# A change to a kernel

A Trainium2 kernel in raw Bass. Each change is traced through the code before it is run; then its result is given, and at the end why.

## The inputs

From the reference program:

~~~python
kernel_name = 'mk_adj_preln_d1_adj_128_b05fe6'
_drawn_inputs = setup_inputs
def setup_inputs(seed: int = 0):
    np.random.seed(seed)
    _w = jnp.asarray
    def _rec_inputs():
        import jax
        import jax.numpy as jnp
        _gk = jax.random.key(seed)
        x = -0.000929 + 1 * jax.random.normal(jax.random.fold_in(_gk, 1), (8192, 128), jnp.float32)
        _a = jax.random.bernoulli(jax.random.fold_in(_gk, 2), 0.000488281, (8192, 8192))
        _a = jnp.logical_or(_a, jnp.swapaxes(_a, -1, -2))
        _a = jnp.logical_or(_a, jnp.eye(8192, dtype=bool))
        adj = _a.astype(jnp.int32)
        return x, adj
    x, adj = _rec_inputs()
    def _L0_gnn_setup():
        import jax, jax.numpy as jnp
        import numpy as np
        N = 8192
        IN_F = 128
        OUT_F = 128
        ALPHA = 0.2
        NEG_INF = -9000000000000000.0
        key = jax.random.key(seed)
        k1, k2, k3, k4 = jax.random.split(key, 4)
        h = jax.random.normal(k1, (N, IN_F), dtype=jnp.float32)
        adj = jax.random.randint(k2, (N, N), 0, 2, dtype=jnp.int32)
        W = jax.random.normal(k3, (IN_F, OUT_F), dtype=jnp.float32) * (1.0 / np.sqrt(IN_F))
        limit = 1.414 * np.sqrt(6.0 / (2 * OUT_F + 1))
        a = jax.random.uniform(k4, (2 * OUT_F, 1), dtype=jnp.float32, minval=-limit, maxval=limit)
        return {'h': h, 'adj': adj, 'W': W, 'a': a}
    _L0_gnn_all = _L0_gnn_setup()
    _L0_gnn_in = {k: v for k, v in _L0_gnn_all.items() if k in ('W', 'a', )}
    del _L0_gnn_all
    return {
        "x": x,
        "adj": adj,
        "L0_gnn_W": _L0_gnn_in["W"],
        "L0_gnn_a": _L0_gnn_in["a"],
    }
def setup_inputs(seed=0):
    import zlib
    import numpy as np
    out = dict(_drawn_inputs(seed))
    spreads = {}
    factors = {}
    for name, (base, spread) in spreads.items():
        noise = np.random.default_rng([zlib.crc32(name.encode()), seed]).standard_normal(out[name].shape)
        drawn = base * np.exp(spread * noise) if base else spread * noise
        out[name] = jnp.asarray(drawn.astype(out[name].dtype))
    for name, factor in factors.items():
        out[name] = (out[name] * factor).astype(out[name].dtype)
    return out
~~~

## The kernel

This version passes the check below. Parts that the changes do not touch are left out, as marked.

~~~python
from contextlib import ExitStack
import concourse.bass as bass
from concourse import mybir
ALU = mybir.AluOpType
ACT = mybir.ActivationFunctionType
AX_X = mybir.AxisListType.X
F32 = mybir.dt.float32
BF16 = mybir.dt.bfloat16
I32 = mybir.dt.int32
U8 = mybir.dt.uint8
P = 128
SLOPE = 0.2
MASKED = -9000000000000000.0
LN_EPS = 1e-5
SAFE_SPREAD = 45.0
TINY = 2.0 ** -98
QUAD = 4
SQ = 32
RUN = 256
WORDS = RUN // QUAD
WB = WORDS // SQ
CHUNK = 4 * RUN
STEPS = CHUNK // P
BAND = CHUNK
TILES = BAND // P
UNIT = BAND // 2
BLOCKS = UNIT // SQ
RAW_SLOTS = 4
GATE_SLOTS = 2
WT_SLOTS = 4
GROUP = QUAD
BANK_TILES = 3
def graph_attention(nc, x, adj, w, a, out):
    N, F = x.shape
    NT = N // P
    BANDS = N // BAND
    CHUNKS = N // CHUNK
    UNITS = 2 * CHUNKS
    GROUPS = NT // GROUP
    FD = F + 1
    FE = F + 2
    PAIR = 2 * STEPS
    PAIRS = CHUNKS // 2
    BAND_STEPS = NT
    GATHER = QUAD
    EARLY = 2
    NORM = float(F) ** 0.5
    assert F == P and BANDS % 2 == 0 and BANDS == CHUNKS and UNITS % RAW_SLOTS == 0 and STEPS % WT_SLOTS == 0
    assert STEPS == 2 * GROUP and TILES == WB * QUAD
    r_rows = nc.dram_tensor("r_rows", (NT, P), F32).ap()
    with ExitStack() as ctx:
        def sb(name, shape, dt=F32):
            return ctx.enter_context(nc.sbuf_tensor(name, shape, dt))
        def sem(name):
            return ctx.enter_context(nc.semaphore(name))
        raw = sb("raw", [P, RAW_SLOTS, BLOCKS, RUN], I32)
        gate = sb("gate", [P, GATE_SLOTS, BLOCKS, RUN], U8)
# ... lines 58 to 80 left out
        mean = sb("mean", [P, NT])
# ... lines 82 to 86 left out
        late_total = sb("late_total", [P, STEPS])
# ... lines 88 to 105 left out
        ps = ctx.enter_context(nc.psum_tensor("ps", [P, 8, 512], F32))
        acc = [ps[:, 3 * k:3 * k + 3, 0:BANK_TILES * FE].rearrange("p b (t f) -> p b t f", f=FE) for k in range(2)]
        zps = [ps[:, 1:3, :], ps[:, 5:7, :]]
        def xt_bank(g):
            return 0 if g < 2 * EARLY and g % 2 else 7
        def product_banks(g):
            return ps[:, 3 + 2 * (g % 2):5 + 2 * (g % 2), 0:2 * FE]
        w_in, a_in = sem("w_in"), sem("a_in")
        x_in = [sem(f"x_in{k}") for k in range(CHUNKS)]
        raw_in = [sem(f"raw_in{k}") for k in range(RAW_SLOTS)]
# ... lines 116 to 124 left out
        late_ready, seed_ready = sem("late_ready"), sem("seed_ready")
        norm_ready, xn_act, xn_pool = sem("norm_ready"), sem("xn_act"), sem("xn_pool")
        xt_ready, ht_ready = sem("xt_ready"), sem("ht_ready")
        wh_done, d_ready, wh_ready = sem("wh_done"), sem("d_ready"), sem("wh_ready")
        hmean_ready, mwh_done, mean_rows_ready = sem("hmean_ready"), sem("mwh_done"), sem("mean_rows_ready")
        z_ready, z_turned, r_ready, rt_ready = sem("z_ready"), sem("z_turned"), sem("r_ready"), sem("rt_ready")
        first_gates, first_turned = sem("first_gates"), sem("first_turned")
        gate_ready, turned_ready = sem("gate_ready"), sem("turned_ready")
        weights_ready, weights_used = sem("weights_ready"), sem("weights_used")
        rden_ready, sums_taken = sem("rden_ready"), sem("sums_taken")
        elu_chain, out_ready = sem("elu_chain"), sem("out_ready")
        last_sums, last_exp, last_chain, last_ready = sem("last_sums"), sem("last_exp"), sem("last_chain"), sem("last_ready")
        g_diag, g_spread = sem("g_diag"), sem("g_spread")
# ... lines 138 to 155 left out
        def load_x(eng, k, group):
            part = slice(group * SQ, (group + 1) * SQ)
            eng.dma_start(xs[part, k * STEPS:(k + 1) * STEPS, :].rearrange("p (w b) f -> p w (b f)", b=QUAD),
                          x_runs[group, k]).then_inc(x_in[k], 16)
        def load_unit(eng, band, unit, groups):
            chunk, half = unit // 2, unit % 2
            slot = unit % RAW_SLOTS
            for group in groups:
                first = chunk * CHUNK + group * RUN
                rows = adj_runs[half][:, :, bass.ds(band, 1), :, first:first + RUN]
                eng.dma_start(raw[group * SQ:(group + 1) * SQ, slot, :, :].rearrange("p (b q) j -> p b q j", q=4),
                              rows.rearrange("x b k q j -> x b (k q) j")).then_inc(raw_in[slot], 16)
        def store_band(eng, band, groups, signal):
            for group in groups:
                part = slice(group * SQ, (group + 1) * SQ)
                rows = out_runs[group][:, bass.ds(band, 1), :, :].rearrange("y k w c -> y (k w) c")
                eng.dma_start(rows, obuf[part, :].rearrange("p (w c) -> p w c", w=WB)).then_inc(signal, 16)
        def safe(eng):
            eng.wait_ge(flag_ready, 1)
            return eng.value_load(flag[0:1, 0:1], min_val=0, max_val=1) == 1
        block = ctx.enter_context(nc.Block())
        @block.sync
        def _(sp):
            sp.dma_start(wext[:, 0:F], w).then_inc(w_in, 16)
            for k in range(2):
                sp.dma_start(a21[:, 1 - k:2 - k], a[k * F:(k + 1) * F, :]).then_inc(a_in, 16)
            for k in range(EARLY):
                for group in (0, 1):
                    load_x(sp, k, group)
            for group in range(4):
                load_x(sp, EARLY, group)
            for u in range(2):
                load_unit(sp, 0, u, (0, 1))
            for u in range(2, RAW_SLOTS):
                for group in range(4):
                    load_x(sp, EARLY + u - 1, group)
                load_unit(sp, 0, u, (0, 1))
            for k in range(EARLY + RAW_SLOTS - 1, CHUNKS):
                for group in range(4):
                    load_x(sp, k, group)
            def safe_path():
                def band_of_loads(band, half, rows=True):
                    for u in range(UNITS):
                        sp.wait_ge(gate_ready, band * UNITS + (u - RAW_SLOTS + 1))
                        load_unit(sp, band, u, (0, 1))
                        if u == UNITS - 4 and rows:
                            sp.wait_ge(r_stored, 16)
                            sp.wait_ge(weights_ready, band * BAND_STEPS + 1)
                            sp.dma_start(rbc[:, 1 - half, :], r_runs[bass.ds(band + 1, 1), :].to_broadcast([P, BAND]))\
                                .then_inc(r_in, 16)
                        if u == UNITS - 1:
                            sp.wait_ge(out_ready, band)
                            store_band(sp, band - 1, range(4), out_done)
                for u in range(RAW_SLOTS, UNITS):
                    sp.wait_ge(gate_ready, u - RAW_SLOTS + 1)
                    load_unit(sp, 0, u, (0, 1))
                band_of_loads(1, 1)
                with sp.Fori(1, BANDS // 2 - 1) as pair:
                    for half in range(2):
                        band_of_loads(pair * 2 + half, half)
                band_of_loads(BANDS - 2, 0)
                band_of_loads(BANDS - 1, 1, rows=False)
                for h in range(2):
                    sp.wait_ge(last_ready, h + 1)
                    for group in (0, 1):
                        part = slice(group * SQ, (group + 1) * SQ)
                        sp.dma_start(out_runs[group][:, BANDS - 1, h, :], obuf[part, h * UNIT:(h + 1) * UNIT])\
                            .then_inc(out_done, 16)
                sp.wait_ge(out_done, (BANDS - 1) * 64 + 128)
# ... lines 225 to 242 left out
        def _(pool):
            links = [0]
            def link(ins):
                links[0] += 1
                ins.then_inc(pool_chain, 1)
                pool.wait_ge(pool_chain, links[0])
            link(nc.gpsimd.memset(identf[:, :], 0.0))
            nc.gpsimd.affine_select(out=identf[:, :], in_=identf[:, :], compare_op=ALU.not_equal, fill=1.0,
                                    base=0, pattern=[[-1, P]], channel_multiplier=1).then_inc(consts, 1)
            nc.gpsimd.memset(ones[:, :], 1.0).then_inc(consts, 1)
            nc.gpsimd.memset(tiny[:, :], TINY).then_inc(consts, 1)
            nc.gpsimd.memset(mean_rows[:, :, :], 0.0).then_inc(consts, 1)
            def normalise(n, odd):
                row = [P, GROUP, F]
                t = slice((2 * n + odd) * GROUP, (2 * n + odd + 1) * GROUP)
                to = xn[n % 2][:, odd * GROUP:(odd + 1) * GROUP, :]
                link(nc.gpsimd.tensor_tensor(to, xs[:, t, :], mean[:, t].unsqueeze(2).to_broadcast(row), ALU.subtract))
                nc.gpsimd.tensor_tensor(to, to, scale[:, t].unsqueeze(2).to_broadcast(row), ALU.mult).then_inc(xn_pool, 1)
            for n in range(EARLY):
                pool.wait_ge(norm_ready, n + 1)
                normalise(n, 1)
            pool.wait_ge(norm_ready, EARLY + 1)
            pool.wait_ge(xt_ready, 2)
            normalise(EARLY, 0)
            normalise(EARLY, 1)
            def late_variances(n):
                pool.wait_ge(stats_done, 2 * n + 2)
                part = slice(n * STEPS, (n + 1) * STEPS)
                even, odd = stats[:, part, 0:3], stats[:, part, 3:6]
                nc.gpsimd.tensor_tensor(late_dif[:, :], even[:, :, 1], odd[:, :, 1], ALU.subtract)
                nc.gpsimd.tensor_tensor(late_var[:, :], even[:, :, 2], odd[:, :, 2], ALU.add)
                link(nc.gpsimd.tensor_tensor(late_total[:, :], even[:, :, 1], odd[:, :, 1], ALU.add))
                link(nc.gpsimd.tensor_tensor(late_dif[:, :], late_dif[:, :], late_dif[:, :], ALU.mult))
                link(nc.gpsimd.tensor_scalar(late_dif[:, :], late_dif[:, :], F / 4, F * LN_EPS, ALU.mult, ALU.add))
                nc.gpsimd.tensor_tensor(late_var[:, :], late_var[:, :], late_dif[:, :], ALU.add).then_inc(late_ready, 1)
                r = scale[:, part]
                pool.wait_ge(seed_ready, n - EARLY)
                for k in range(3):
                    of = seed[:, :].bitcast(F32) if k == 0 else r
                    link(nc.gpsimd.tensor_tensor(root[:, :], of, of, ALU.mult))
                    link(nc.gpsimd.tensor_tensor(root[:, :], root[:, :], late_var[:, :], ALU.mult))
                    link(nc.gpsimd.tensor_scalar(root[:, :], root[:, :], -0.5, 1.5, ALU.mult, ALU.add))
                    link(nc.gpsimd.tensor_tensor(r, of, root[:, :], ALU.mult))
                link(nc.gpsimd.tensor_tensor(root[:, :], late_total[:, :], r, ALU.mult))
                link(nc.gpsimd.tensor_scalar(shift[:, part], root[:, :], -0.5, None, ALU.mult))
                pool.sem_inc(norm_ready, 1)
            for n in range(EARLY + 1, CHUNKS):
                late_variances(n)
            base = links[0]
            def general_path():
                LINKS = 3
                pool.sem_inc(g_hacc_free, 2)
                def finish_tile(k, t):
# ... lines 296 to 298 left out
                    def chained(ins):
                        done[0] += 1
                        ins.then_inc(pool_chain, 1)
                        pool.wait_ge(pool_chain, tile * LINKS + (base + done[0]))
                    pool.wait_ge(g_rden, tile + 1)
                    chained(nc.gpsimd.tensor_tensor(g_hp, g_hacc[half][:, 0:F], rden[:, half, 0, 0:1].to_broadcast([P, F]),
                                                    ALU.mult))
                    pool.sem_inc(g_hacc_free, 1)
                    nc.gpsimd.tensor_scalar(g_n, g_hp, 0.0, None, ALU.min).then_inc(g_neg, 1)
                    chained(nc.gpsimd.tensor_scalar(g_hp, g_hp, 0.0, -1.0, ALU.max, ALU.add))
                    if not isinstance(k, int) or t >= 2:
                        pool.wait_ge(g_stored[half], k * (TILES // 2 * 64) + t // 2 * 64)
                    chained(nc.gpsimd.tensor_tensor(
                        g_o[half], g_hp, xs[:, bass.ds(tile, 1), :].rearrange("p t f -> p (t f)"), ALU.add))
# ... lines 313 to 325 left out
                for half in range(2):
                    pool.wait_ge(g_stored[half], NT // 2 * 64)
            with pool.If(safe(pool)):
                pool.nop()
            with pool.Else():
                general_path()
                pool.nop()
            pool.nop()
        @block.scalar
        def _(act):
            for k in range(EARLY):
                for group in (2, 3):
                    load_x(act, k, group)
            for u in range(2):
                load_unit(act, 0, u, (2, 3))
            def normalise(n, odd):
                if odd == 0:
                    act.wait_ge(norm_ready, n + 1)
                    if n >= 2:
                        act.wait_ge(xt_ready, 2 * n - 2)
                for u in range(GROUP):
                    t = (2 * n + odd) * GROUP + u
                    ins = nc.scalar.activation(xn[n % 2][:, odd * GROUP + u, :], xs[:, t, :], ACT.Identity,
                                               bias=shift[:, t:t + 1], scale=scale[:, t:t + 1])
                ins.then_inc(xn_act, 1)
            def relu(g):
                act.wait_ge(xt_ready, g + 1)
                if g >= 2:
                    act.wait_ge(wh_done, g - 1)
                nc.scalar.activation(ht[:, g % 2, :], ps[:, xt_bank(g), :], ACT.Relu, scale=NORM,
                                     accum_out=hsum[:, g:g + 1]).then_inc(ht_ready, 1)
            def pairs(columns):
                return columns.rearrange("p (b t) -> p b t", b=2)
            def source_factors(g):
                act.wait_ge(wh_done, g + 1)
                act.wait_ge(bias_ready, 1)
                tiles = slice(g * GROUP, (g + 1) * GROUP)
                s2 = product_banks(g)[:, :, F::FE]
                nc.scalar.activation(pairs(wh[:, tiles, F]), s2, ACT.Exp, bias=bias[:, 0:1], scale=SLOPE)
                nc.scalar.activation(pairs(beta[:, tiles]), s2, ACT.Exp, bias=bias[:, 1:2], scale=1.0 - SLOPE)\
                    .then_inc(d_ready, 1)
            def deviations(n):
                act.wait_ge(var_ready, n + 1)
                part = slice(n * STEPS, (n + 1) * STEPS)
                nc.scalar.activation(scale[:, part], var[:, :], ACT.Sqrt).then_inc(std_ready, 1)
            deviations(0)
            act.wait_ge(norms_done, 1)
            nc.scalar.activation(bound[:, :], ps[:, 1, 0:2], ACT.Sqrt, scale=float(F)).then_inc(bound_ready, 1)
            normalise(0, 0)
            deviations(1)
            relu(0)
            relu(1)
            deviations(2)
            normalise(1, 0)
            def safe_path():
                def form_gates(band, u):
                    turn = u // RAW_SLOTS + 1
                    act.wait_ge(raw_in[u % RAW_SLOTS], band * (UNITS // RAW_SLOTS * 64) + turn * 64)
                    if not isinstance(band, int) or band * UNITS + u >= GATE_SLOTS:
                        act.wait_ge(turned_ready, band * UNITS + (u - GATE_SLOTS + 1))
                    nc.scalar.activation(gate[:, u % GATE_SLOTS, :, :], raw[:, u % RAW_SLOTS, :, :], ACT.Sign)\
                        .then_inc(gate_ready, 1)
                def load_next(band, u):
                    act.wait_ge(gate_ready, band * UNITS + (u + 1))
                    ahead = u + RAW_SLOTS
                    load_unit(act, band + ahead // UNITS, ahead % UNITS, (2, 3))
                def exp_rows(band):
                    act.wait_ge(z_turned, band + 1)
                    nc.scalar.activation(rbc[:, band, :].rearrange("p (b i) -> p b i", b=2), zps[band], ACT.Exp,
                                         scale=SLOPE - 1.0).then_inc(r_ready, 1)
                def store_rows():
                    act.wait_ge(z_turned, 3)
                    nc.scalar.activation(rt[0:NT, :], ps[0:NT, 6, 0:P], ACT.Exp, scale=SLOPE - 1.0).then_inc(rt_ready, 1)
                    act.wait_ge(rt_ready, 1)
                    act.dma_start(r_rows, rt[0:NT, :]).then_inc(r_stored, 16)
# ... lines 401 to 404 left out
                    for t in range(TILES):
                        rows, columns = slice(t * F, (t + 1) * F), acc[half][:, t // BANK_TILES, t % BANK_TILES, 0:F]
                        by = rden[:, half, t // BANK_TILES, t % BANK_TILES:t % BANK_TILES + 1]
                        nc.scalar.activation(hbuf[:, rows], columns, ACT.Copy, scale=by)
                        ins = nc.scalar.activation(ebuf[:, rows], columns, ACT.Exp, scale=by)
                    ins.then_inc(sums_taken, 1)
                def first_band():
                    source_factors(0)
                    source_factors(1)
                    load_unit(act, 0, 2, (2, 3))
                    relu(2)
                    relu(3)
                    source_factors(2)
                    exp_rows(0)
                    source_factors(3)
                    form_gates(0, 0)
                    load_unit(act, 0, 3, (2, 3))
                    act.wait_ge(raw_in[1], 64)
                    for k in range(WB):
                        words = slice(k * P, (k + 1) * P)
                        nc.scalar.activation(gate[:, 1, :, words], raw[:, 1, :, words], ACT.Sign)\
                            .then_inc(gate_ready if k == WB - 1 else first_gates, 1)
                    relu(4)
                    for u in range(2):
                        load_next(0, u)
                    for u in range(2, UNITS):
                        form_gates(0, u)
                        n = u // 2 + 1
                        if u % 2 == 1 and 5 <= u <= 13:
                            normalise(n, 0)
                            normalise(n, 1)
                        if u == 4:
                            exp_rows(1)
                        if u % 2 == 0 and 6 <= u <= 14:
                            relu(2 * (u // 2))
                        if u % 2 == 1 and 5 <= u <= 15:
                            relu(2 * (u // 2) + 1)
                        if u % 2 == 0 and 6 <= u <= 14:
                            source_factors(2 * (u // 2 - 1))
                            source_factors(2 * (u // 2 - 1) + 1)
                        load_next(0, u)
                def band_of_gates(band, half, last=False):
                    for u in range(UNITS):
                        form_gates(band, u)
                        if isinstance(band, int) and band == 1:
                            if u == 0:
                                source_factors(GROUPS - 2)
                                source_factors(GROUPS - 1)
                            if u == 3:
                                store_rows()
                        if u + RAW_SLOTS < UNITS or not last:
                            load_next(band, u)
                        if u == 6:
                            take_sums(band - 1, 1 - half)
# ... lines 459 to 505 left out
        def _(dve):
            links = [0]
            def link(ins):
                links[0] += 1
                ins.then_inc(dve_chain, 1)
                dve.wait_ge(dve_chain, links[0])
            def statistics(n, part):
                dve.wait_ge(x_in[n], 64)
                for u in range(part * GROUP, (part + 1) * GROUP):
                    t = n * STEPS + u
                    ins = nc.vector.bn_stats(stats[:, t, :], xs[:, t, :])
                ins.then_inc(stats_done, 1)
            def variances(n):
                dve.wait_ge(stats_done, 2 * n + 2)
                part = slice(n * STEPS, (n + 1) * STEPS)
                even, odd = stats[:, part, 0:3], stats[:, part, 3:6]
                nc.vector.tensor_tensor(dif[:, :], even[:, :, 1], odd[:, :, 1], ALU.subtract)
                nc.vector.tensor_tensor(var[:, :], even[:, :, 2], odd[:, :, 2], ALU.add)
                link(nc.vector.tensor_tensor(total[:, :], even[:, :, 1], odd[:, :, 1], ALU.add))
                nc.vector.tensor_scalar(mean[:, part], total[:, :], 0.5, None, ALU.mult)
                link(nc.vector.scalar_tensor_tensor(dif[:, :], dif[:, :], F / 4, dif[:, :], ALU.mult, ALU.mult))
                nc.vector.scalar_tensor_tensor(var[:, :], var[:, :], F * LN_EPS, dif[:, :], ALU.add, ALU.add)\
                    .then_inc(var_ready, 1)
            def deviations(n):
                part = slice(n * STEPS, (n + 1) * STEPS)
                dve.wait_ge(std_ready, n + 1)
                link(nc.vector.reciprocal(scale[:, part], scale[:, part]))
                link(nc.vector.scalar_tensor_tensor(shift[:, part], total[:, :], -0.5, scale[:, part], ALU.mult, ALU.mult))
                dve.sem_inc(norm_ready, 1)
            def seeds(n):
                dve.wait_ge(late_ready, n - EARLY)
                link(nc.vector.tensor_scalar(seed[:, :], late_var[:, :].bitcast(I32), 1, None, ALU.arith_shift_right))
                nc.vector.tensor_scalar(seed[:, :], seed[:, :], -1, 0x5F3759DF, ALU.mult, ALU.add).then_inc(seed_ready, 1)
            dve.wait_ge(wt_turned, 1)
            nc.vector.tensor_copy(wt[:, :], ps[:, 4, 0:P]).then_inc(wt_ready, 1)
            for part in range(2):
                statistics(0, part)
# ... lines 543 to 547 left out
            nc.vector.scalar_tensor_tensor(squares[:, 0:1], v, 0.0, v, ALU.max, ALU.mult)
            nc.vector.scalar_tensor_tensor(squares[:, 1:2], v, 0.0, v, ALU.min, ALU.mult).then_inc(squares_ready, 1)
            deviations(0)
            for part in range(2):
                statistics(1, part)
            variances(1)
            dve.wait_ge(bound_ready, 1)
            nc.vector.tensor_scalar(bias[:, 0:1], bound[:, 0:1], -SLOPE, None, ALU.mult)
            nc.vector.tensor_scalar(bias[:, 1:2], bound[:, 0:1], SLOPE - 1.0, None, ALU.mult).then_inc(bias_ready, 1)
            link(nc.vector.tensor_tensor(spread[:, :], bound[:, 0:1], bound[:, 1:2], ALU.add))
            nc.vector.tensor_scalar(flag[:, :], spread[:, :], SAFE_SPREAD, None, ALU.is_le).then_inc(flag_ready, 1)
            deviations(1)
            for part in range(2):
                statistics(2, part)
            variances(2)
            deviations(2)
            common = links[0]
            def safe_path():
                def take_products(g):
                    dve.wait_ge(d_ready, g + 1)
                    tiles = slice(g * GROUP, (g + 1) * GROUP)
                    source = product_banks(g).rearrange("p b (t f) -> p b t f", f=FE)
                    to = wh[:, tiles, :].rearrange("p (b t) f -> p b t f", b=2)
                    nc.vector.tensor_tensor(to[:, :, :, 0:F], source[:, :, :, 0:F],
                                            to[:, :, :, F:FD].to_broadcast([P, 2, 2, F]), ALU.mult)
                    nc.vector.tensor_copy(to[:, :, :, FD], source[:, :, :, FD]).then_inc(wh_ready, 1)
                def z_of_tiles(first, count, groups):
                    dve.wait_ge(wh_ready, groups)
                    part = slice(first, first + count)
                    nc.vector.tensor_scalar(zcol[:, part], wh[:, part, FD], bound[:, 0:1], 0.0, ALU.add, ALU.max)\
                        .then_inc(z_ready, 1)
# ... lines 579 to 597 left out
                                          piece[:, 2, :].unsqueeze(1).to_broadcast([P, BANK_TILES, F]))
                    nc.vector.tensor_copy(mean_rows[:, :, F], identf[:, 0:1].to_broadcast([P, BANK_TILES]))\
                        .then_inc(mean_rows_ready, 1)
                def turn_unit(slot, chunk, half):
                    words = gate[:, slot, :, :].bitcast(I32).rearrange("p k (w y) -> p w k y", w=WB)
                    return nc.vector.transpose(turned[:, chunk, :, half * UNIT:(half + 1) * UNIT], words)
                def turn_first(k):
                    dve.wait_ge(gate_ready if k == WB - 1 else first_gates, 2 if k == WB - 1 else 1)
                    words = gate[:, 1, :, :].bitcast(I32).rearrange("p k (w y) -> p w k y", w=WB)[:, k]
                    nc.vector.transpose(turned[:, 0, k, UNIT:2 * UNIT], words)\
                        .then_inc(turned_ready if k == WB - 1 else first_turned, 1)
                def weigh(band, half, jt, v, chunk):
                    dve.wait_ge(weights_used, band * BAND_STEPS + (jt + 1))
                    nc.vector.scalar_tensor_tensor(
                        weights[:, v % WT_SLOTS, :], rbc[:, half, :], beta[:, bass.ds(jt, 1)],
                        turned_bytes[:, chunk, v // QUAD, :, v % QUAD], ALU.max, ALU.mult)\
                        .then_inc(weights_ready, 1)
                def steps(band, half, pair, first=False, last=False):
                    for u in range(PAIR):
                        chunk, v = u // STEPS, u % STEPS
                        if v == 0:
                            dve.wait_ge(turned_ready, band * UNITS + pair * 4 + (2 * chunk + 2))
                        weigh(band, half, pair * PAIR + u, v, chunk)
                        if v in (3, 6) and not (last and chunk == 1):
                            ahead = 2 * chunk + 1 + v // 3
                            dve.wait_ge(gate_ready, band * UNITS + pair * 4 + (ahead + 1))
                            turn_unit(ahead % GATE_SLOTS, 1 - chunk, v // 3 - 1).then_inc(turned_ready, 1)
                        if isinstance(pair, int):
                            if (pair, u) == (0, 5):
# ... lines 627 to 633 left out
                def reciprocals(band, half):
                    dve.wait_ge(weights_used, band * BAND_STEPS + (BAND_STEPS + WT_SLOTS))
                    nc.vector.reciprocal(rden[:, half, :, :], acc[half][:, :, :, F]).then_inc(rden_ready, 1)
# ... lines 637 to 650 left out
                def first_band():
                    dve.wait_ge(r_ready, 1)
                    for c in range(CHUNKS):
                        for s in range(STEPS):
                            if c == 0 and s == 0:
                                dve.wait_ge(turned_ready, 1)
                                dve.wait_ge(first_turned, 1)
                            elif s == 0 or (c, s) == (0, QUAD):
                                dve.wait_ge(turned_ready, 2 * c + 2)
                            weigh(0, 0, c * STEPS + s, s, c % 2)
                            if (c, s) == (0, 1):
                                turn_first(1)
                            if s in (3, 6):
                                ahead = 2 * c + 1 + s // 3
                                dve.wait_ge(gate_ready, ahead + 1)
                                turn_unit(ahead % GATE_SLOTS, 1 - c % 2, s // 3 - 1).then_inc(turned_ready, 1)
                            n = c + EARLY + 1
                            if n < CHUNKS and s < 2:
                                statistics(n, s)
                            if n < CHUNKS and s == 4:
                                seeds(n)
                            if EARLY <= c + 1 < CHUNKS and s in (5, 6):
                                take_products(2 * (c + 1) + s - 5)
                            if (c, s) == (CHUNKS - 2, 2):
                                sum_of_rows()
                            if (c, s) == (CHUNKS - 2, 7):
                                z_of_tiles(2 * TILES, NT - 2 * TILES, GROUPS)
                            if (c, s) == (CHUNKS - 1, 2):
                                mean_in_pieces()
                def band_of_weights(band, half, last=False):
                    if isinstance(band, int) and band == 1:
                        dve.wait_ge(r_ready, 2)
                    else:
                        dve.wait_ge(r_in, (band - 1) * 16)
# ... lines 685 to 711 left out
                        residual = xs[:, band * TILES + h * QUAD:band * TILES + (h + 1) * QUAD, :]
                        nc.vector.tensor_tensor(obuf[:, c], ebuf[:, c], residual.rearrange("p t f -> p (t f)"), ALU.add)\
                            .then_inc(last_ready, 1)
                take_products(0)
                take_products(1)
                z_of_tiles(0, TILES, 2)
                take_products(2)
                take_products(3)
                z_of_tiles(TILES, TILES, 4)
                dve.wait_ge(gate_ready, 1)
                turn_unit(0, 0, 0).then_inc(turned_ready, 1)
                turn_first(0)
                first_band()
                band_of_weights(1, 1)
                with dve.Fori(1, BANDS // 2 - 1) as pair:
                    for half in range(2):
# ... lines 728 to 731 left out
            def general_path():
                links[0] = common
                def take_products(g):
                    dve.wait_ge(wh_done, g + 1)
                    tiles = slice(g * GROUP, (g + 1) * GROUP)
                    nc.vector.tensor_copy(wh[:, tiles, :].rearrange("p (b t) f -> p b (t f)", b=2), product_banks(g))\
                        .then_inc(wh_ready, 1)
                for n in range(CHUNKS):
                    if n > EARLY:
                        for part in range(2):
                            statistics(n, part)
                        seeds(n)
                    for g in (2 * n, 2 * n + 1):
                        take_products(g)
                dve.wait_ge(wh_ready, GROUPS)
                row = [P, GROUP, P]
                eye = identf[:, :].unsqueeze(1).to_broadcast(row)
                dve.sem_inc(g_adj_free, 1)
                for k in range(2, RAW_SLOTS):
                    dve.wait_ge(raw_in[k], 64)
                here = links[0]
                with dve.Fori(0, GROUPS) as g:
                    nc.vector.tensor_tensor(g_eyes,
                                            wh[:, bass.ds(g * GROUP, GROUP), F:FD].to_broadcast(row),
                                            eye, ALU.mult).then_inc(g_diag, 1)
                    dve.wait_ge(g_spread, g + 1)
                    nc.vector.tensor_copy(s2_all[:, bass.ds(g * GROUP * P, GROUP * P)], ps[:, 4, :])\
# ... lines 759 to 763 left out
                TILE_LINKS = 5
                def tile_of_rows(tile, half):
                    def chained(k, ins):
                        ins.then_inc(dve_chain, 1)
                        dve.wait_ge(dve_chain, tile * TILE_LINKS + (start + k))
# ... lines 769 to 805 left out
        def _(pe):
# ... lines 807 to 814 left out
            def turn(g):
                n, odd = g // 2, g % 2
                if n < EARLY:
                    pe.wait_ge(xn_pool if odd else xn_act, n + 1)
                elif n == EARLY:
                    pe.wait_ge(xn_pool, EARLY + odd + 1)
                else:
                    pe.wait_ge(xn_act, EARLY + 2 * (n - EARLY - 1) + odd + 1)
                if g >= 2:
                    pe.wait_ge(ht_ready, g - 1 if g < 2 * EARLY else g)
                for u in range(GROUP):
                    ins = nc.tensor.transpose(ps[:, xt_bank(g), u * P:(u + 1) * P],
                                              xn[g // 2 % 2][:, g % 2 * GROUP + u, :], identf[:, :])
                ins.then_inc(xt_ready, 1)
            def products(g):
                pe.wait_ge(wa_ready, 1)
                pe.wait_ge(ht_ready, g + 1)
                if g >= 2:
                    pe.wait_ge(wh_ready, g - 1)
                for u in range(GROUP):
                    ins = nc.tensor.matmul(product_banks(g)[:, u // 2, u % 2 * FE:(u % 2 + 1) * FE],
                                           ht[:, g % 2, u * P:(u + 1) * P], wext[:, :], start=True, stop=True)
                ins.then_inc(wh_done, 1)
            turn(0)
            turn(1)
            def safe_path():
                def turn_z(band):
                    pe.wait_ge(z_ready, band + 1)
                    for t in range(TILES):
                        tile = band * TILES + t
                        ins = nc.tensor.transpose(zps[band][:, t // 4, t % 4 * P:(t % 4 + 1) * P],
                                                  zcol[:, tile:tile + 1].to_broadcast([P, P]), identf[:, :])
                    ins.then_inc(z_turned, 1)
                def turn_all_z():
                    pe.wait_ge(z_ready, 3)
                    nc.tensor.transpose(ps[0:NT, 6, 0:P], zcol[:, :], identf[:, :]).then_inc(z_turned, 1)
                def mean_row():
                    pe.wait_ge(hmean_ready, 1)
                    nc.tensor.matmul(ps[:, 7, 0:F], hmean[:, :], wext[:, 0:F], start=True, stop=True).then_inc(mwh_done, 1)
# ... lines 854 to 867 left out
                def chunk_of_products(band, chunk, half, start=False, stop=False):
                    for u in range(STEPS):
                        if stop and u == STEPS - 1:
                            add_mean(half)
                        multiply(band, chunk, u, half, start and u == 0, stop and u == STEPS - 1)
                def first_band():
                    for c in range(CHUNKS):
                        pe.wait_ge(wh_ready, 2 * c + 2)
                        for u in range(STEPS):
                            n = c + EARLY
                            if (c, u) == (0, 1):
                                turn_z(1)
                            if u == 3 and n < CHUNKS:
                                turn(2 * n + 1)
                            if u == 7 and n < CHUNKS:
                                if c == 0:
                                    pe.wait_ge(r_ready, 2)
                                products(2 * n)
                                products(2 * n + 1)
                            if u == 7 and n + 1 < CHUNKS:
                                turn(2 * n + 2)
                            if (c, u) == (CHUNKS - 2, 5):
                                mean_row()
                            if (c, u) == (CHUNKS - 1, 2):
                                turn_all_z()
                            last = c * STEPS + u == BAND_STEPS - 1
                            if last:
                                add_mean(0)
                            multiply(0, c, u, 0, c + u == 0, last)
                def band_of_products(band, half):
                    if not isinstance(band, int) or band > 1:
                        pe.wait_ge(sums_taken, band - 1)
                    chunk_of_products(band, 0, half, start=True)
                    with pe.Fori(1, CHUNKS - 1) as chunk:
                        chunk_of_products(band, chunk, half)
                    chunk_of_products(band, CHUNKS - 1, half, stop=True)
                products(0)
                turn(2)
                products(1)
                turn(3)
                products(2)
                turn_z(0)
                products(3)
                turn(4)
                first_band()
                band_of_products(1, 1)
                with pe.Fori(1, BANDS // 2 - 1) as pair:
                    for half in range(2):
                        band_of_products(pair * 2 + half, half)
                for half in range(2):
# ... lines 918 to 961 left out
_INS = ["x", "adj", "L0_gnn_W", "L0_gnn_a"]
_OUT = ((8192, 128), "float32")
def kernel(**inputs):
# ... lines 965 to 970 left out
    for name in _INS:
        v = _np.ascontiguousarray(inputs[name])
        arrays[f"in_{name}"] = v
        args.append(nc.dram_tensor(f"in_{name}", v.shape, _mybir.dt.from_np(v.dtype), kind="ExternalInput").ap())
    shape, dtype = _OUT
    args.append(nc.dram_tensor("out_x", shape, _mybir.dt.from_np(_np.dtype(dtype)), kind="ExternalOutput").ap())
# ... lines 977 to 980 left out
~~~

## The check

Each version is built for the chip and then run in the instruction-level simulator with its race detector on. The run must end, and the outputs must be finite and agree with the reference within bounds. A version can fail by a data race, a semaphore race, a deadlock, NaN or inf, wrong values, a read of memory that it has not written, or a refusal by the build. The simulator fills memory that was never written with NaN and refuses most reads of bytes that still belong to an earlier tile. The race detector takes semaphore waits and drains, with what follows from them, as order. Queue order serves between TensorE's matmuls and transposes, except in the row-tile case below; on another engine it does not order a compute instruction's write after an earlier compute instruction's read, whatever the distance. It also counts as data races, when nothing orders them, two engines on one PSUM bank and 32-partition quadrant, reads included; two matmuls from different row tiles of one tiling mode into one bank and quadrant; and two Pool instructions in which different Q7 cores both read or both write the same 16 partitions, the cores being counted from each operand's start partition. A wait on an engine's compute instruction covers its earlier compute instructions. Most reads of SBUF or PSUM bytes last written under another tensor's name are refused, padding included.

## Change 1, to the kernel above

~~~diff
--- before.py
+++ after.py
@@ -44,6 +44,7 @@
     BAND_STEPS = NT
     GATHER = QUAD
     EARLY = 2
+    AHEAD = 2
     NORM = float(F) ** 0.5
     assert F == P and BANDS % 2 == 0 and BANDS == CHUNKS and UNITS % RAW_SLOTS == 0 and STEPS % WT_SLOTS == 0
     assert STEPS == 2 * GROUP and TILES == WB * QUAD
@@ -128,7 +129,7 @@
         wh_done, d_ready, wh_ready = sem("wh_done"), sem("d_ready"), sem("wh_ready")
         hmean_ready, mwh_done, mean_rows_ready = sem("hmean_ready"), sem("mwh_done"), sem("mean_rows_ready")
         z_ready, z_turned, r_ready, rt_ready = sem("z_ready"), sem("z_turned"), sem("r_ready"), sem("rt_ready")
-        first_gates, first_turned = sem("first_gates"), sem("first_turned")
+        first_gates, first_half, first_turned = sem("first_gates"), sem("first_half"), sem("first_turned")
         gate_ready, turned_ready = sem("gate_ready"), sem("turned_ready")
         weights_ready, weights_used = sem("weights_ready"), sem("weights_used")
         rden_ready, sums_taken = sem("rden_ready"), sem("sums_taken")
@@ -177,20 +178,19 @@
         @block.sync
         def _(sp):
             sp.dma_start(wext[:, 0:F], w).then_inc(w_in, 16)
+            for group in (0, 1):
+                load_x(sp, 0, group)
             for k in range(2):
                 sp.dma_start(a21[:, 1 - k:2 - k], a[k * F:(k + 1) * F, :]).then_inc(a_in, 16)
-            for k in range(EARLY):
+            for k in range(1, EARLY + AHEAD):
                 for group in (0, 1):
                     load_x(sp, k, group)
-            for group in range(4):
-                load_x(sp, EARLY, group)
-            for u in range(2):
+            for u in range(RAW_SLOTS):
                 load_unit(sp, 0, u, (0, 1))
-            for u in range(2, RAW_SLOTS):
-                for group in range(4):
-                    load_x(sp, EARLY + u - 1, group)
-                load_unit(sp, 0, u, (0, 1))
-            for k in range(EARLY + RAW_SLOTS - 1, CHUNKS):
+                if u >= AHEAD:
+                    for group in range(4):
+                        load_x(sp, EARLY + u, group)
+            for k in range(EARLY + RAW_SLOTS, CHUNKS):
                 for group in range(4):
                     load_x(sp, k, group)
             def safe_path():
@@ -261,10 +261,6 @@
             for n in range(EARLY):
                 pool.wait_ge(norm_ready, n + 1)
                 normalise(n, 1)
-            pool.wait_ge(norm_ready, EARLY + 1)
-            pool.wait_ge(xt_ready, 2)
-            normalise(EARLY, 0)
-            normalise(EARLY, 1)
             def late_variances(n):
                 pool.wait_ge(stats_done, 2 * n + 2)
                 part = slice(n * STEPS, (n + 1) * STEPS)
@@ -276,7 +272,7 @@
                 link(nc.gpsimd.tensor_scalar(late_dif[:, :], late_dif[:, :], F / 4, F * LN_EPS, ALU.mult, ALU.add))
                 nc.gpsimd.tensor_tensor(late_var[:, :], late_var[:, :], late_dif[:, :], ALU.add).then_inc(late_ready, 1)
                 r = scale[:, part]
-                pool.wait_ge(seed_ready, n - EARLY)
+                pool.wait_ge(seed_ready, n - EARLY + 1)
                 for k in range(3):
                     of = seed[:, :].bitcast(F32) if k == 0 else r
                     link(nc.gpsimd.tensor_tensor(root[:, :], of, of, ALU.mult))
@@ -286,6 +282,11 @@
                 link(nc.gpsimd.tensor_tensor(root[:, :], late_total[:, :], r, ALU.mult))
                 link(nc.gpsimd.tensor_scalar(shift[:, part], root[:, :], -0.5, None, ALU.mult))
                 pool.sem_inc(norm_ready, 1)
+            late_variances(EARLY)
+            link(nc.gpsimd.tensor_scalar(mean[:, EARLY * STEPS:(EARLY + 1) * STEPS], late_total[:, :], 0.5, None, ALU.mult))
+            pool.wait_ge(xt_ready, 2)
+            normalise(EARLY, 0)
+            normalise(EARLY, 1)
             for n in range(EARLY + 1, CHUNKS):
                 late_variances(n)
             base = links[0]
@@ -333,7 +334,7 @@
             pool.nop()
         @block.scalar
         def _(act):
-            for k in range(EARLY):
+            for k in range(EARLY + AHEAD):
                 for group in (2, 3):
                     load_x(act, k, group)
             for u in range(2):
@@ -375,7 +376,6 @@
             deviations(1)
             relu(0)
             relu(1)
-            deviations(2)
             normalise(1, 0)
             def safe_path():
                 def form_gates(band, u):
@@ -408,41 +408,55 @@
                         nc.scalar.activation(hbuf[:, rows], columns, ACT.Copy, scale=by)
                         ins = nc.scalar.activation(ebuf[:, rows], columns, ACT.Exp, scale=by)
                     ins.then_inc(sums_taken, 1)
+                def first_words(u, k, ready):
+                    act.wait_ge(raw_in[u], 64)
+                    words = slice(k * P, (k + 1) * P)
+                    nc.scalar.activation(gate[:, u, :, words], raw[:, u, :, words], ACT.Sign).then_inc(ready, 1)
+                def load_ahead(u):
+                    ahead = u + AHEAD
+                    if ahead >= RAW_SLOTS:
+                        act.wait_ge(gate_ready, ahead - RAW_SLOTS + 1)
+                    load_unit(act, ahead // UNITS, ahead % UNITS, (2, 3))
                 def first_band():
                     source_factors(0)
                     source_factors(1)
-                    load_unit(act, 0, 2, (2, 3))
+                    first_words(0, 0, first_gates)
+                    load_ahead(0)
                     relu(2)
                     relu(3)
+                    exp_rows(0)
+                    first_words(1, 0, first_gates)
+                    act.wait_ge(first_half, 1)
+                    act.sem_inc(gate_ready, 1)
+                    first_words(1, 1, gate_ready)
+                    load_ahead(1)
                     source_factors(2)
-                    exp_rows(0)
                     source_factors(3)
-                    form_gates(0, 0)
-                    load_unit(act, 0, 3, (2, 3))
-                    act.wait_ge(raw_in[1], 64)
-                    for k in range(WB):
-                        words = slice(k * P, (k + 1) * P)
-                        nc.scalar.activation(gate[:, 1, :, words], raw[:, 1, :, words], ACT.Sign)\
-                            .then_inc(gate_ready if k == WB - 1 else first_gates, 1)
                     relu(4)
-                    for u in range(2):
-                        load_next(0, u)
                     for u in range(2, UNITS):
                         form_gates(0, u)
-                        n = u // 2 + 1
-                        if u % 2 == 1 and 5 <= u <= 13:
-                            normalise(n, 0)
-                            normalise(n, 1)
+                        if u < UNITS - 1:
+                            load_ahead(u)
+                        n = u // 2
+                        if u == 3:
+                            relu(5)
                         if u == 4:
                             exp_rows(1)
-                        if u % 2 == 0 and 6 <= u <= 14:
-                            relu(2 * (u // 2))
-                        if u % 2 == 1 and 5 <= u <= 15:
-                            relu(2 * (u // 2) + 1)
-                        if u % 2 == 0 and 6 <= u <= 14:
-                            source_factors(2 * (u // 2 - 1))
-                            source_factors(2 * (u // 2 - 1) + 1)
-                        load_next(0, u)
+                        if u % 2 == 0 and u >= 6:
+                            relu(2 * n)
+                        if u % 2 == 1 and u >= 7:
+                            relu(2 * n + 1)
+                        if u % 2 == 0 and u >= 6:
+                            source_factors(2 * n - 2)
+                            source_factors(2 * n - 1)
+                        if u % 2 == 0 and 4 <= u <= 12:
+                            normalise(n + 1, 0)
+                            normalise(n + 1, 1)
+                        if u == UNITS - 2:
+                            load_ahead(u + 1)
+                        if u == UNITS - 1:
+                            load_ahead(u + 1)
+                            load_ahead(u + 2)
                 def band_of_gates(band, half, last=False):
                     for u in range(UNITS):
                         form_gates(band, u)
@@ -533,7 +547,7 @@
                 link(nc.vector.scalar_tensor_tensor(shift[:, part], total[:, :], -0.5, scale[:, part], ALU.mult, ALU.mult))
                 dve.sem_inc(norm_ready, 1)
             def seeds(n):
-                dve.wait_ge(late_ready, n - EARLY)
+                dve.wait_ge(late_ready, n - EARLY + 1)
                 link(nc.vector.tensor_scalar(seed[:, :], late_var[:, :].bitcast(I32), 1, None, ALU.arith_shift_right))
                 nc.vector.tensor_scalar(seed[:, :], seed[:, :], -1, 0x5F3759DF, ALU.mult, ALU.add).then_inc(seed_ready, 1)
             dve.wait_ge(wt_turned, 1)
@@ -557,10 +571,9 @@
             link(nc.vector.tensor_tensor(spread[:, :], bound[:, 0:1], bound[:, 1:2], ALU.add))
             nc.vector.tensor_scalar(flag[:, :], spread[:, :], SAFE_SPREAD, None, ALU.is_le).then_inc(flag_ready, 1)
             deviations(1)
-            for part in range(2):
-                statistics(2, part)
-            variances(2)
-            deviations(2)
+            for n in range(EARLY, EARLY + 2):
+                for part in range(2):
+                    statistics(n, part)
             common = links[0]
             def safe_path():
                 def take_products(g):
@@ -601,8 +614,13 @@
                 def turn_unit(slot, chunk, half):
                     words = gate[:, slot, :, :].bitcast(I32).rearrange("p k (w y) -> p w k y", w=WB)
                     return nc.vector.transpose(turned[:, chunk, :, half * UNIT:(half + 1) * UNIT], words)
+                def second_words():
+                    dve.wait_ge(raw_in[0], 64)
+                    words = slice(P, 2 * P)
+                    nc.vector.tensor_scalar(gate[:, 0, :, words], raw[:, 0, :, words], 0, None, ALU.is_gt)\
+                        .then_inc(first_half, 1)
                 def turn_first(k):
-                    dve.wait_ge(gate_ready if k == WB - 1 else first_gates, 2 if k == WB - 1 else 1)
+                    dve.wait_ge(gate_ready if k == WB - 1 else first_gates, 2)
                     words = gate[:, 1, :, :].bitcast(I32).rearrange("p k (w y) -> p w k y", w=WB)[:, k]
                     nc.vector.transpose(turned[:, 0, k, UNIT:2 * UNIT], words)\
                         .then_inc(turned_ready if k == WB - 1 else first_turned, 1)
@@ -665,10 +683,16 @@
                                 dve.wait_ge(gate_ready, ahead + 1)
                                 turn_unit(ahead % GATE_SLOTS, 1 - c % 2, s // 3 - 1).then_inc(turned_ready, 1)
                             n = c + EARLY + 1
-                            if n < CHUNKS and s < 2:
-                                statistics(n, s)
+                            if n > EARLY + 1 and n < CHUNKS and s == 1:
+                                statistics(n, 1)
+                            if n + 1 < CHUNKS and s == 7:
+                                statistics(n + 1, 0)
                             if n < CHUNKS and s == 4:
                                 seeds(n)
+                            if (c, s) in ((0, 4), (0, 5)):
+                                take_products(s - 2)
+                            if (c, s) == (0, 5):
+                                z_of_tiles(TILES, TILES, 4)
                             if EARLY <= c + 1 < CHUNKS and s in (5, 6):
                                 take_products(2 * (c + 1) + s - 5)
                             if (c, s) == (CHUNKS - 2, 2):
@@ -715,10 +739,10 @@
                 take_products(0)
                 take_products(1)
                 z_of_tiles(0, TILES, 2)
-                take_products(2)
-                take_products(3)
-                z_of_tiles(TILES, TILES, 4)
-                dve.wait_ge(gate_ready, 1)
+                seeds(EARLY)
+                second_words()
+                dve.wait_ge(first_gates, 1)
+                dve.wait_ge(first_half, 1)
                 turn_unit(0, 0, 0).then_inc(turned_ready, 1)
                 turn_first(0)
                 first_band()
@@ -737,9 +761,10 @@
                     nc.vector.tensor_copy(wh[:, tiles, :].rearrange("p (b t) f -> p b (t f)", b=2), product_banks(g))\
                         .then_inc(wh_ready, 1)
                 for n in range(CHUNKS):
-                    if n > EARLY:
+                    if n >= EARLY + 2:
                         for part in range(2):
                             statistics(n, part)
+                    if n >= EARLY:
                         seeds(n)
                     for g in (2 * n, 2 * n + 1):
                         take_products(g)
@@ -876,12 +901,18 @@
                         for u in range(STEPS):
                             n = c + EARLY
                             if (c, u) == (0, 1):
+                                turn(4)
+                            if (c, u) == (0, 5):
+                                turn(5)
+                            if (c, u) == (0, 6):
                                 turn_z(1)
-                            if u == 3 and n < CHUNKS:
+                            if (c, u) == (1, 2):
+                                pe.wait_ge(r_ready, 2)
+                                products(4)
+                                products(5)
+                            if u == 4 and EARLY < n < CHUNKS:
                                 turn(2 * n + 1)
-                            if u == 7 and n < CHUNKS:
-                                if c == 0:
-                                    pe.wait_ge(r_ready, 2)
+                            if u == 7 and EARLY < n < CHUNKS:
                                 products(2 * n)
                                 products(2 * n + 1)
                             if u == 7 and n + 1 < CHUNKS:
@@ -902,13 +933,12 @@
                         chunk_of_products(band, chunk, half)
                     chunk_of_products(band, CHUNKS - 1, half, stop=True)
                 products(0)
+                products(1)
                 turn(2)
-                products(1)
                 turn(3)
+                turn_z(0)
                 products(2)
-                turn_z(0)
                 products(3)
-                turn(4)
                 first_band()
                 band_of_products(1, 1)
                 with pe.Fori(1, BANDS // 2 - 1) as pair:
~~~

### Trace

1. Hunks in order. Constants: NT=64, CHUNKS=8, UNITS=16, STEPS=8, WB=2, EARLY=2.
- `AHEAD = 2`; new semaphore `first_half`.
- SP: x loads reordered; groups 0,1 for chunks 0..3; all groups for chunks 4..7.
- Pool: chunk 2 moves to `late_variances(2)`, plus a new `mean` write; `seed_ready` target +1.
- ACT: x groups 2,3 for chunks 0..3; `deviations(2)` removed.
- ACT `first_band`: `first_words`, `load_ahead`; relu, source_factors, normalise reordered; `gate`, `raw`, `gate_ready`, `first_gates`.
- DVE: `late_ready` target +1; statistics 2 and 3 early; `second_words` writes `gate[:,0]`; `turn_first` waits for 2; take_products(2,3) and the second `z_of_tiles` move into `first_band`; general path adjusted.
- PE: turn(4), turn(5), turn_z(1), products(4,5) moved; prologue reordered.

2. x loads. Chunks 0..3 get 2 groups from SP and 2 from ACT, so 64. Chunks 4, 5 load at u=2,3, and chunks 6, 7 from `range(6, 8)`, 4 groups each. Every `x_in[n]` reaches 64.

3. Statistics count. The prologue gives (0,0)..(3,1), 8 increments. In `first_band`, n=c+3: s=7 issues (n+1,0) for c=0..3, giving 4,5,6,7; s=1 issues (n,1) for n=4..7. The order holds, so `stats_done` ≥ 2n+2 covers chunk n. Seeds: seeds(2) waits `late_ready` 1, seeds(3..7) at s=4 wait 2..6. Pool waits `seed_ready` n-1, which matches. `norm_ready` is 2 from DVE, then 3 after late_variances(2); ACT normalise(3) waits 4, given by late_variances(3).

4. The new `mean` write. It follows linked instructions that cover `late_total`, and is itself linked before `normalise(2,0)` reads `mean`. `scale` for chunk 2 was written with links. `late_total` is rewritten by late_variances(3) after that link. Does seeds(3) overwrite `seed` while Pool still reads it? It waits `late_ready` 2, which follows Pool's linked loop. Closed.

5. `gate` writes. ACT `first_words(0,0)` writes words 0:128 of slot 0 and DVE `second_words` writes 128:256, as i32 to u8 in SBUF. `turn_unit(0,0,0)` waits `first_gates` 1 and `first_half` 1, so both halves are written. `turn_first(0)` waits `first_gates` 2 (slot 1, k=0). `gate_ready` gets 1 from `act.sem_inc` and 2 from `first_words(1,1)`. The sem_inc is a sequencer instruction, and by the Trainium skill ("PSUM — Partial Sum Buffer") it does not signal completion of earlier engine work. Target 1 releases reloads of raw slot 0. The reader `first_words(0,0)` is covered, because `relu(2)` and later waits do not wait on ACT itself, so this needs a check: `first_half` comes from DVE, issued before DVE's wait on `first_gates`. So neither the sem_inc nor its preceding wait covers ACT's read of `raw[:,0]`, unless a chain exists.

6. Testing that chain. SP does `sp.wait_ge(gate_ready, 1)` for u=4 and then DMAs into raw slot 0, groups 0,1. ACT's sequence is first_words(0,0), load_ahead(0), relu(2), relu(3), exp_rows(0), first_words(1,0), wait `first_half`, sem_inc.
- relu(2) waits `xt_ready` 3: turn(2) waits `ht_ready` 1 and `xn_act` 2, both earlier than first_words(0,0).
- relu(3) waits `xt_ready` 4 and `wh_done` 2: turn(3) waits `ht_ready` 2 and `xn_pool` 2, again earlier.
- exp_rows(0) waits `z_turned` 1: turn_z(0) waits `z_ready` 1, from take_products(0,1), from `d_ready` 2, which is source_factors(1), just before first_words(0,0). turn_z(0) now precedes products(2), so no `ht_ready` 3 enters this chain.
- `first_half`: DVE's prior waits are `d_ready` 2, `late_ready` 1, `raw_in[0]`. Pool's `late_ready` 1, in late_variances(2), depends on stats and `norm_ready` 2 only.

No wait before the sem_inc covers an ACT instruction at or after first_words(0,0). The wait for `gate_ready` ≥ 1 can be met by the sem_inc, which the sequencer executes before it dispatches first_words(1,1). The SP DMA writing `raw[0:64, 0]` is therefore unordered against ACT's Sign read of `raw[:, 0, :, 0:128]`. The check does not let ACT's queue order put this write after that earlier read. In the passing code that increment was attached to `form_gates(0,0)` itself. DVE's read in `second_words` is covered by `first_half`. ACT's own `load_ahead(2)` follows form_gates(0,2), which waits `turned_ready` 1 and so `first_gates` 1; only the SP load is exposed.

7. Is it also a semaphore race? `gate_ready` 1 always comes from the sem_inc, since first_words(1,1) is dispatched after it. The counts are in a fixed order, so the fault is in the data and not in the count.

8. PE and ACT order, looking for a deadlock. PE c=0 waits `wh_ready` 2. turn(4) at u=1 waits `xn_pool` 3 and `ht_ready` 4; Pool needs seeds(2) and `xt_ready` 2, both early. DVE take_products(2) at s=4 waits `d_ready` 3; ACT source_factors(2) needs `wh_done` 3, from the PE prologue. products(2) and (3) wait `wh_ready` 1 and 2. ACT relu(4) waits turn(4), then form_gates(2) waits `turned_ready` 1. DVE s=3 waits `gate_ready` 3, so it depends on turn(4) at PE u=1, which needs only multiply 0. form_gates(3) needs `turned_ready` 2, then relu(5) waits turn(5) at u=5, which needs weights 0..4. DVE s=6 needs `gate_ready` 4, already given. turn_z(1) at u=6 waits `z_ready` 2 from s=5. turn(6) at (0,7) waits `xn_act` 3, from normalise(3,0) at ACT u=4. form_gates(4) waits `turned_ready` 3 (s=3), and exp_rows(1) needs turn_z(1), issued earlier. The wait chain resolves.

9. Later chunks. PE c=1 waits `wh_ready` 4. products(4,5) are at (1,2); source_factors(4,5) at ACT u=6 come after form_gates(6), which needs `turned_ready` 5 (DVE c=1, s=3), and after relu(6). DVE (1,5) waits `d_ready` 5, reachable. turn(7) at (1,4) waits `ht_ready` 7 and `xn_act` 4, both from u ≤ 6. relu(7) at u=7 follows form_gates(7), which needs `turned_ready` 6 from (1,6); products(7) at (1,7) waits on it without blocking DVE's s=6. No cycle is found here.

10. PSUM. turn_z(1) writes banks 5,6, which held products(3); `z_ready` 2 follows `wh_ready` 4, so they were read. products(5) waits `r_ready` 2. turn_z(0) writes banks 1,2, and the first multiply depends on weights gated by `r_ready` 1. relu(3) reads bank 0; weigh follows `r_ready` 1 from the later exp_rows(0), which covers it. `multiply` is left out.

11. Raw loads from ACT. load_ahead covers units 2..16 for u=0..14, then 17, then 18 and 19. Target ahead-3 matches the unit four back; 19 waits for 16, which is form_gates(15). Each unit is loaded once, and the `raw_in` totals are unchanged.

12. Weighing. Counts, deadlock and PSUM checks close. The open fault is step 6: the SP reload of raw slot 0 after `gate_ready` 1 has no semaphore path from ACT's `first_words(0,0)` read. It is missing on every schedule, and the race detector should report it early in band 0, provided it does not treat the sem_inc as draining ACT. The forecast is a data race.

Verdict before the run: it fails with a data race (chance of passing: 17 in 100).

### Result

The version failed with a data race.

~~~text
RaceCondition: Single-core race (core 0)
WRITE(raw) without proper synchronization with prior op READ(raw) which is Activation instruction #30, but this WRITE is only synchronized with Activation instructions through #29. The current op is SDMA packets on HWDGE queue of SP (qSPDynamicHW) engines 0,1,2,3,4,5,6,7,8,9,10,11,12,13,14,15 (#35 on engine 0).
Prior Instruction I-1889 : ACT Activation wait:S[raw_in0]>=64 out=[dt.uint8@gate_set:[[8192, 128], [256, 16], [1, 128]]] in=[dt.int32@raw_set:[[16384, 128], [256, 16], [1, 128]], 0, 1, 0] func=ActivationFunctionType.Sign  update:S[first_gates]++1
Current Instruction I-100 :  SP DMACopy wait:S[gate_ready]>=1 out=[dt.int32@raw_set:[[16384, 32], [256, 16], [1, 256]]] in=[dt.int32@in_adj_set+2048:[[8192, 128], [2097152, 4], [1, 256]]] queue=qSPDynamicHW mode=Copy oob_is_err=True cce_op=AluOpType.bypass single_packet=False ant_dge_precooked=False  update:S[raw_in0]+=16
~~~

## Trying a fix

Steps 5 and 6 found this fault: Activation #30 is the `first_words(0, 0)` read of `raw`, and the SP copy waiting `gate_ready` 1 refills slot 0, covered only through #29. The `sem_inc` must follow that read's completion, so ACT waits on `first_gates` before it.

~~~diff
--- before.py
+++ after.py
@@ -428,4 +428,5 @@
                     first_words(1, 0, first_gates)
                     act.wait_ge(first_half, 1)
+                    act.wait_ge(first_gates, 2)
                     act.sem_inc(gate_ready, 1)
                     first_words(1, 1, gate_ready)
~~~

Both increments of `first_gates` come from ACT instructions issued before the new wait, so it cannot block for ever, and at 2 no increment is left uncounted. With `first_half` it puts both reads of raw slot 0 before the `sem_inc`. No count changes. The remaining risk is a second fault that this early stop hid, in the reordered PSUM work or in left-out lines; the traced chains close, so a pass is likely. Chance of passing: 84 in 100.

The patched version passed the check.

The run confirms that the added wait removes the reported race, and the check finds no second fault; the patched version was not run on a chip. The patch cures the fault. Only the first count of `first_gates` is needed for slot 0; waiting for 2 also holds the `sem_inc`, and with it SP's reload, until `first_words(1, 0, first_gates)` completes. Otherwise the change is kept whole.

## Why change 1 failed

By the Trainium skill, "PSUM — Partial Sum Buffer", a `nop` or semaphore operation that the sequencer runs alone waits for earlier engine instructions to be dispatched, not completed, so without a wait or a drain before it that covers them, its increment signals no completion. Before the change, `form_gates(0, 0)` carried `.then_inc(gate_ready, 1)` on the reading instruction itself.

The order is missing on a chip too. If the DMA lands first, unit 4's adjacency enters unit 0's gates. Whether the timing ever allows that is not run.

The trace in hindsight. Step 6 decided it, with the right reader, writer and semaphore; step 5 raised it. The result settles step 12's doubt: the detector does not take `sem_inc` as draining ACT.

Step 5 is false in one sentence: "The reader `first_words(0,0)` is covered". It is not covered, as the step's own end and step 6 found.

Step 10 left `multiply` unchecked because its lines are left out. The patched version adds one wait and passes, so in the simulator no second fault stood behind this one.

To carry over. When an increment moves from an engine instruction's `then_inc` to a bare `sem_inc`, list every access that the count was ordering, reads and writes, those on the same engine included. Check that a wait or a drain before the `sem_inc`, or another wait of the engine that the count releases, covers the completion of each one.
